# A change to a kernel

A Trainium2 kernel in raw Bass. Each change is traced through the code before it is run; then its result is given, and at the end why.

## The inputs

From the reference program:

~~~python
kernel_name = 'mk_conv_attn_hybrid_d4_conv_nchw128_r4_ca248a'
~~~

The reference program's inputs, by name, type and shape:

~~~text
x: float32 [16, 32, 16, 16]
L0_conv_A: float32 [16, 16]
L0_conv_Bm: float32 [16, 64]
L0_conv_Cm: float32 [64, 16]
L0_conv_D: float32 [64]
L0_conv_W_in: float32 [64, 32]
L0_conv_b_in: float32 [64]
L0_conv_W_out: float32 [32, 64]
L0_conv_b_out: float32 [32]
L0_conv_gamma: float32 [32]
L0_conv_beta: float32 [32]
L1_conv_w1: float32 [16, 32]
L1_conv_b1: float32 [16]
L1_conv_a1: float32 []
L1_conv_w2: float32 [16, 32]
L1_conv_b2: float32 [16]
L1_conv_a2: float32 []
L1_conv_wa: float32 [32, 32]
L1_conv_ba: float32 [32]
L1_conv_aa: float32 []
L2_attn_wq: float32 [32, 32]
L2_attn_wk: float32 [32, 32]
L2_attn_wv: float32 [32, 32]
L2_attn_wo: float32 [32, 32]
L2_attn_lora_A_q: float32 [8, 32]
L2_attn_lora_B_q: float32 [32, 8]
L2_attn_lora_A_k: float32 [8, 32]
L2_attn_lora_B_k: float32 [32, 8]
L2_attn_lora_A_v: float32 [8, 32]
L2_attn_lora_B_v: float32 [32, 8]
L2_ffn_W: float32 [32, 32]
L2_ffn_V: float32 [32, 32]
L2_ffn_gamma: float32 [32]
L2_ffn_beta: float32 [32]
L3_attn_fwd_in_proj: float32 [32, 164]
L3_attn_fwd_conv_w: float32 [96, 4]
L3_attn_fwd_conv_b: float32 [96]
L3_attn_fwd_A_log: float32 [4]
L3_attn_fwd_dt_bias: float32 [4]
L3_attn_fwd_D: float32 [4]
L3_attn_fwd_norm_w: float32 [64]
L3_attn_fwd_out_proj: float32 [64, 32]
L3_attn_bwd_in_proj: float32 [32, 164]
L3_attn_bwd_conv_w: float32 [96, 4]
L3_attn_bwd_conv_b: float32 [96]
L3_attn_bwd_A_log: float32 [4]
L3_attn_bwd_dt_bias: float32 [4]
L3_attn_bwd_D: float32 [4]
L3_attn_bwd_norm_w: float32 [64]
L3_attn_bwd_out_proj: float32 [64, 32]
L3_ffn_ffn_w1: float32 [33, 19, 32, 128]
L3_ffn_ffn_b1: float32 [33, 19, 128]
L3_ffn_ffn_w2: float32 [33, 19, 128, 32]
L3_ffn_ffn_b2: float32 [33, 19, 32]
L3_ffn_wq: float32 [33, 19, 32, 32]
L3_ffn_wk: float32 [33, 19, 32, 32]
L3_ffn_wv: float32 [33, 19, 32, 32]
L3_ffn_wo: float32 [33, 19, 32, 32]
L3_ffn_attn_mask: bool [33, 19]
L3_ffn_ffn_mask: bool [33, 19]
~~~

## The kernel

This version passes the check below. Parts that the changes do not touch are left out, as marked.

~~~python
from contextlib import ExitStack
import numpy as np
import concourse.bass as bass
from concourse import mybir
ALU = mybir.AluOpType
ACT = mybir.ActivationFunctionType
F32 = mybir.dt.float32
BF16 = mybir.dt.bfloat16
U32 = mybir.dt.uint32
I32 = mybir.dt.int32
AX = mybir.AxisListType.X
P = 128
B, C, T = 16, 32, 256
G = P // C
J = B // G
N = J * T
HALF = N // 2
TT = T // P
HEADS = 4
HD = C // HEADS
E2 = 2 * C
NS = 16
PH = E2 // HEADS
K = 4
NB, NOPS, HID = 33, 19, 128
ARENA = 29696
STATES = B * (T + 1)
BANKS = 8
STEP_BANK = HALF // B
assert BANKS * STEP_BANK == T
UNITS = 3 * B
STEPS = (4, 3, 3)
assert np.prod(STEPS) >= NB
EPS = 1e-5
MASKED = -1e30
ROWS = 2 * G * HEADS
WEIGHTS = [
    ("ident", P), ("centre", P), ("avg_by_group", G), ("block", P), ("eps", 1), ("one", 1),
    ("L0_W_in", P), ("L0_BmT", P), ("L0_AT", P), ("L0_Cm", P), ("L0_W_outT", P),
    ("L0_D", 1), ("L0_b_in", 1), ("L0_W_inT", E2), ("L0_beta", 1), ("L0_gamma", 1), ("L0_b_out", 1),
# ... lines 41 to 53 left out
COL = {}
NW = 0
# ... lines 56 to 58 left out
CONSTS = [("identb", P), ("zeros", P), ("mask_above", P), ("mask_below", P), ("zeros2", P)]
CCOL = {}
NC = 0
# ... lines 62 to 64 left out
def hybrid_block(nc, x, weights, consts, w1, b1, w2, b2, wq, wk, wv, wo, attn_mask, ffn_mask, out):
    with ExitStack() as ctx:
        def sb(name, shape, dt=F32):
            return ctx.enter_context(nc.sbuf_tensor(name, shape, dt))
        class Signals(dict):
            def __missing__(self, what):
                self[what] = ctx.enter_context(nc.semaphore("s_" + what.replace(" ", "_")))
                return self[what]
        s = Signals()
        class Chain:
            def __init__(self, eng, sem):
                self.eng, self.sem, self.n = eng, sem, 0
            def __call__(self, ins):
                self.n += 1
                ins.then_inc(self.sem, 1)
                self.eng.wait_ge(self.sem, self.n)
        ps = ctx.enter_context(nc.psum_tensor("ps", [P, 8, HALF], F32))
        wsb = sb("wsb", [P, NW])
        csb = sb("csb", [P, NC], BF16)
        def W(name, rows=P):
            at, w = COL[name]
            return wsb[0:rows, at:at + w]
        def CB(name, rows=P):
            at, w = CCOL[name]
            return csb[0:rows, at:at + w]
        def CB_pair(first, second):
            assert CCOL[first][0] + CCOL[first][1] == CCOL[second][0]
            return csb[:, CCOL[first][0]:CCOL[second][0] + CCOL[second][1]]
        def banks(a, b):
            return ps[:, a:b, :].rearrange("p a b -> p (a b)")
        X = sb("X", [P, N])
        xc = sb("xc", [P, N])
        sq = sb("sq", [P, N])
        sigma = sb("sigma", [P, J * TT * G])
        xn = sb("xn", [P, N])
        u_w = sb("u_w", [P, P])
# ... lines 101 to 107 left out
        mv = sb("mv", [P, J, 2])
        rstd = sb("rstd", [P, J])
        prob = sb("prob", [P, 2, 3 * HALF])
        prob6 = prob[:].rearrange("p a (b c) -> p (a b) c", c=HALF)
        oat = sb("oat", [P, N])
        lora = sb("lora", [P, 3, P])
# ... lines 114 to 118 left out
            def __init__(self):
                self.at = 0
            def __call__(self, *dims):
                n = int(np.prod(dims))
                v = arena[:, self.at:self.at + n]
                self.at += n
                assert self.at <= ARENA - STATES
                names = " ".join("abcd"[:len(dims)])
                if len(dims) == 1:
                    return v
                return v.rearrange(f"p ({names}) -> p {names}", **dict(zip("abcd", dims)))
# ... lines 130 to 144 left out
        fst = sb("fst", [P, 8])
# ... lines 146 to 170 left out
        Xj = X[:].rearrange("p (j t) -> p j t", j=J)
        def halves(t):
            return [t[:, h * HALF:(h + 1) * HALF] for h in range(2)]
        def norm_tensor(pe, n):
            for h in range(2):
                pe.wait_ge(s["X ready"], n + 1)
                nc.tensor.matmul(ps[:, h, :], W("centre"), halves(X)[h], start=True, stop=True).then_inc(s["centred"], 1)
            for h in range(2):
                pe.wait_ge(s["squares"], 2 * n + h + 1)
                for jt in range(h * 4, h * 4 + 4):
                    mm = nc.tensor.matmul(ps[:, 6 + h, jt * G:(jt + 1) * G], sq[:, jt * P:(jt + 1) * P], W("avg_by_group"),
                                          start=True, stop=True)
                mm.then_inc(s["variance"], 1)
            for h in range(2):
                pe.wait_ge(s["1/sigma"], 2 * n + h + 1)
                for jt in range(h * 4, h * 4 + 4):
                    mm = nc.tensor.matmul(ps[:, 2 + h, (jt % 4) * P:(jt % 4 + 1) * P],
                                          sq[:, jt * P:(jt + 1) * P], W("ident"),
                                          start=True, stop=True)
                mm.then_inc(s["1/sigma rows"], 1)
        def norm_vector(dve, n):
            for h in range(2):
                dve.wait_ge(s["squares"], 2 * n + h + 1)
                nc.vector.tensor_copy(halves(xc)[h], ps[:, h, :]).then_inc(s["centred copy"], 1)
            for h in range(2):
                dve.wait_ge(s["sigma"], 2 * n + h + 1)
                cols = sigma[:, h * 4 * G:(h + 1) * 4 * G]
                nc.vector.reciprocal(cols, cols).then_inc(s["1/sigma by token"], 1)
                dve.wait_ge(s["1/sigma by token"], 2 * n + h + 1)
                nc.vector.tensor_copy(halves(sq)[h].rearrange("p (a c) -> p a c", c=C),
                                      cols.unsqueeze(2).to_broadcast([P, 4 * G, C])).then_inc(s["1/sigma"], 1)
            for h in range(2):
                dve.wait_ge(s["1/sigma rows"], 2 * n + h + 1)
                dve.wait_ge(s["centred copy"], 2 * n + h + 1)
                nc.vector.tensor_tensor(halves(xn)[h], halves(xc)[h], ps[:, 2 + h, :], ALU.mult).then_inc(s["normalised"], 1)
        def norm_scalar(act, n):
            act.preload_act_table(ACT.Sqrt)
            for h in range(2):
                act.wait_ge(s["centred"], 2 * n + h + 1)
                nc.scalar.activation(halves(sq)[h], ps[:, h, :], ACT.Square).then_inc(s["squares"], 1)
            for h in range(2):
                act.wait_ge(s["variance"], 2 * n + h + 1)
                cols = slice(h * 4 * G, (h + 1) * 4 * G)
                nc.scalar.activation(sigma[:, cols], ps[:, 6 + h, cols], ACT.Sqrt, bias=W("eps")).then_inc(s["sigma"], 1)
        xnj = xn[:].rearrange("p (j t) -> p j t", j=J)
        def bank_fill(n, k, g, rows, w_in):
            mm = nc.tensor.matmul(ps[0:rows, k, g * P:(g + 1) * P], w_in[:, C * g:C * g + rows],
                                  xnj[:, :, STEP_BANK * k:STEP_BANK * (k + 1)], start=(g == 0), stop=True, skip_group_check=True)
            if g == G - 1:
                mm.then_inc(s["bank filled"], 1)
        def bank_out(k, g, rows, w_out):
            mm = nc.tensor.matmul(ps[C * g:C * g + C, k, 0:P], w_out, states[0:rows, g, :, STEP_BANK * k + 1:STEP_BANK * (k + 1) + 1],
                                  start=True, stop=True)
            if g == G - 1:
                mm.then_inc(s["bank out"], 1)
        def step_columns(k, rows, t):
            return ps[0:rows, k, :].rearrange("p (b t) -> p b t", t=STEP_BANK)[:, :, t]
        def recur_tensor(pe, n, rows, w_in, w_state, w_out):
            for t in range(T):
                k, r = t // STEP_BANK, t % STEP_BANK
                if r == 0 and n == 0:
                    pe.wait_ge(s["bank biased"], k + 1)
                if t > 0:
                    pe.wait_ge(s["state"], n * T + t)
                nc.tensor.matmul(step_columns(k, rows, r), w_state, states[0:rows, :, :, t].rearrange("p g j -> p (g j)"),
                                 start=False, stop=True, skip_group_check=True).then_inc(s["pre-state"], 1)
                if k > 0 and r in (4, 7, 10, 13):
                    bank_out(k - 1, (r - 4) // 3, rows, w_out)
                if k < BANKS - 1 and r in (17, 20, 23, 26):
                    if n == 0 and k + 1 == 6 and r == 17:
                        pe.wait_ge(s["L0 skip added"], 2)
                    if n == 1 and STEP_BANK * (k + 1) == P and r == 17:
                        pe.wait_ge(s["F input"], 2)
                    bank_fill(n, k + 1, (r - 17) // 3, rows, w_in)
            pe.wait_ge(s["state"], (n + 1) * T)
            for g in range(G):
                bank_out(BANKS - 1, g, rows, w_out)
        def recur_scalar(act, n, rows, func):
            for t in range(T):
                act.wait_ge(s["pre-state"], n * T + t + 1)
                nc.scalar.activation(states[0:rows, :, :, t + 1].rearrange("p g j -> p (g j)"),
                                     step_columns(t // STEP_BANK, rows, t % STEP_BANK), func).then_inc(s["state"], 1)
        def add_bank_out(dve, n, k):
            dve.wait_ge(s["bank out"], BANKS * n + k + 1)
            cols = Xj[:, :, STEP_BANK * k:STEP_BANK * (k + 1)]
            return nc.vector.tensor_tensor(cols, cols, ps[:, k, 0:P].rearrange("p (j t) -> p j t", j=J), ALU.add)
        def gate(dve, link, d, j):
            dve.wait_ge(s["M products"], 3 * B * d + 12 * (j + 1))
            link(nc.vector.scalar_tensor_tensor(yg[:, j, :], xf[:, j, :], W(("fwd", "bwd")[d] + "_D"), ps[:, 6 + j % 2, :],
                                                ALU.mult, ALU.add))
            dve.wait_ge(s["M z"], 4 * (d + 1))
            nc.vector.tensor_tensor(yg[:, j, :], yg[:, j, :], zf[:, j, :], ALU.mult).then_inc(s["M y"], 1)
        def decay_part(link, d, part):
            rows, dst = cs[ROWS * d:ROWS * (d + 1), :, :], c3[ROWS * part:ROWS * (part + 1), :, :]
            link(nc.vector.tensor_copy(dst, rows))
            if part < 2:
                link(nc.vector.tensor_tensor(rows, rows, dst, ALU.subtract))
        def decay_operand(d, k):
            sums = c3[:, :, 1 - d:1 - d + T]
            if k < G:
                return nc.vector.tensor_scalar(key_side[d][k // 2][:, k % 2, :].rearrange("p (j t) -> p j t", j=J), sums,
                                               W("key_rows")[:, k:k + 1], W("query_ones")[:, k:k + 1], ALU.mult, ALU.add)
            h = k - G
            return nc.vector.tensor_scalar(query_side[d][:, h, :].rearrange("p (j t) -> p j t", j=J), sums,
                                           W("query_rows")[:, h:h + 1], W("key_minus_ones")[:, h:h + 1], ALU.mult, ALU.add)
# ... lines 276 to 327 left out
        M_BLOCKS = (((0, 0), (0, 1), (1, 1)), ((0, 0), (1, 0), (1, 1)))
        block = ctx.enter_context(nc.Block())
# ... lines 330 to 345 left out
            def attention(i, op, n):
                for m, w in enumerate((wq, wk, wv, wo)):
                    sp.dma_start(w4[:, m, :], w[bass.ds(i, 1), bass.ds(op, 1), :, :].rearrange("a b c d -> (a b) c d")
                                 .to_broadcast([G, C, C])).then_inc(s["R attention weights"], 16)
            def feed_forward(i, op, n, step):
                at = (bass.ds(i, 1), bass.ds(op, 1))
                sp.dma_start(w1s, w1[at[0], at[1], :, :].rearrange("a b c d -> (a b) c d").to_broadcast([G, C, HID]))\
                    .then_inc(s["R first weights"], 16)
                sp.wait_ge(s["R ffn written"], n * 2)
                sp.dma_start(b1s, b1[at[0], at[1], :].rearrange("a b (c d) -> (a b c) d", d=1)).then_inc(s["R ffn weights"], 16)
                sp.dma_start(w2s, w2[at[0], at[1], :, :].rearrange("a b c d -> (a b c) d")).then_inc(s["R ffn weights"], 16)
                sp.dma_start(b2s, b2[at[0], at[1], :].rearrange("a b (c d) -> (a b) c d", d=1).to_broadcast([G, C, 1]))\
                    .then_inc(s["R ffn weights"], 16)
# ... lines 359 to 363 left out
        def _(pe):
# ... lines 365 to 367 left out
            nc.tensor.matmul(ps[0:E2, 5, 0:1], W("L0_W_inT", C), W("L0_beta", C), start=True, stop=True).then_inc(s["L0 folds"], 1)
            pe.wait_ge(s["L0 z bias"], 1)
            nc.tensor.matmul(ps[:, 4, 2 * P:3 * P], W("L0_W_in", E2), d_wout[:], start=True, stop=True)
            nc.tensor.matmul(ps[:, 5, 2:3], W("L0_BmT", E2), z_b[:], start=True, stop=True)
            nc.tensor.matmul(ps[:, 5, 1:2], d_wout[:], z_b[:], start=True, stop=True).then_inc(s["L0 folds"], 1)
            norm_tensor(pe, 0)
            pe.wait_ge(s["L0 weights"], 1)
            pe.wait_ge(s["normalised"], 2)
            for g in range(G):
                bank_fill(0, 0, g, NS, u_w[:])
            for h in range(2):
                nc.tensor.matmul(ps[:, 6 + h, :], g2[:], halves(xn)[h], start=True, stop=True).then_inc(s["L0 skip"], 1)
            recur_tensor(pe, 0, NS, u_w[:], W("L0_AT", NS)[:, 0:NS], g1[0:NS, 0:C])
            pe.wait_ge(s["weights loaded"], 16)
            for i, w in enumerate("qkv"):
                mm = nc.tensor.matmul(ps[:, 0, i * P:(i + 1) * P], W("L2_A_" + w, HD), W(f"L2_B_{w}T", HD), start=True, stop=True)
            mm.then_inc(s["lora products"], 1)
            pe.wait_ge(s["gn done"], 1)
            for i, w in enumerate(("L1_w2T", "L1_w1T", "L1_waT")):
                for h in range(2):
                    nc.tensor.matmul(ps[:, 2 * i + h, :], W(w), halves(xn)[h], start=True, stop=True).then_inc(s["L1 proj"], 1)
            queries = pm[:, 1, :].rearrange("p (j t) -> p j t", j=J)
            pe.wait_ge(s["L1 prelu"], 2)
# ... lines 391 to 444 left out
            for u in range(UNITS + 5):
# ... lines 446 to 488 left out
                if u >= 7 and (u - 7) % 3 == 0:
                    b = (u - 7) // 3
                    pe.wait_ge(s["L2 attended"], b + 1)
                    nc.tensor.matmul(ps[C * (b % G):C * (b % G) + C, 6 + b % 2, T:2 * T], W("L2_wo_by_head"),
                                     oat[:, (b % G) * T:(b % G + 1) * T], start=True, stop=True).then_inc(s["L2 out"], 1)
            norm_tensor(pe, 2)
            pe.wait_ge(s["normalised"], 6)
            for h in range(2):
                nc.tensor.matmul(ps[:, 4 + h, :], W("F_WT"), halves(xn)[h], start=True, stop=True).then_inc(s["F proj"], 1)
            pe.wait_ge(s["F row stats"], 1)
            nc.tensor.matmul(ps[:, 6, 0:2], W("avg_g"), fst[:, 0:2], start=True, stop=True).then_inc(s["F stats"], 1)
            pe.wait_ge(s["F input"], 1)
            for g in range(G):
                bank_fill(1, 0, g, C, W("ident"))
            recur_tensor(pe, 1, C, W("ident"), W("F_VT", C)[:, 0:C], W("ident", C)[:, 0:C])
            norm_tensor(pe, 3)
            pe.wait_ge(s["normalised"], 8)
            for h in range(2):
                mm = nc.tensor.matmul(ps[0:2 * ROWS, 4 + h, :], W("M_dtW"), halves(xn)[h], start=True, stop=True)
            mm.then_inc(s["M dt proj"], 1)
            def project_x(d):
                off = (K - 1) * d
                for gp in range(2):
                    for h in range(2):
                        for gl in range(2):
                            mm = nc.tensor.matmul(ps[E2 * gl:E2 * (gl + 1), 2 * gp + h, :], wx[:, d, :],
                                                  xs[:, 2 * h:2 * h + 2, 2 * gp + gl, off:off + T], start=True, stop=True)
                        mm.then_inc(s["M x proj"], 1)
            def project_z(d):
                for gp in range(2):
                    for h in range(2):
                        nc.tensor.matmul(ps[:, 2 * gp + h, :], W(("fwd", "bwd")[d] + "_z")[:, gp * P:(gp + 1) * P], halves(xn)[h],
                                         start=True, stop=True).then_inc(s["M z proj"], 1)
            def project_out(d):
                pe.wait_ge(s["M squares"], J * (d + 1))
                for bank, lhs, rhs, done in ((4, W("avg_e"), zf, s["M mean squares"]), (6, wout[:, d, :], yg, s["M out"])):
                    for h in range(2):
                        for gp in range(2):
                            mm = nc.tensor.matmul(ps[2 * C * gp:2 * C * (gp + 1), bank + h, :], lhs,
                                                  rhs[:, 2 * h:2 * h + 2, gp * T:(gp + 1) * T], start=True, stop=True)
                        mm.then_inc(done, 1)
# ... lines 530 to 674 left out
            def feed_forward(i, op, n, step):
                for k in range(2 * G):
                    if k >= 4:
                        done = s["R relu scalar"] if k % 2 == 0 else s["R relu vector"]
                        pe.wait_ge(done, n * 4 + (k - 4) // 2 + 1)
                    if k < G:
                        pe.wait_ge(s["R first weights spread"], n * G + (k + 1))
                    nc.tensor.matmul(ps[:, k % 4, :], w1z[:, k % G, :], halves(xn)[k // G], start=True, stop=True)\
                        .then_inc(s["R hidden"], 1)
                    if k in (5, 7):
                        h = (k - 5) // 2
                        pe.wait_ge(s["R ffn weights"], n * 48 + 48)
                        for name in ("R relu scalar", "R relu vector"):
                            pe.wait_ge(s[name], n * 4 + (2 * h + 2))
                        for g in range(G):
                            nc.tensor.matmul(ps[C * g:C * g + C, 4 + h, :], w2s, hidden[:, G * h + g, :], start=True, stop=True)\
                                .then_inc(s["R ffn out"], 1)
            routed("tensor", pe, attention, feed_forward)
        @block.scalar
        def _(act):
            norm_scalar(act, 0)
            act.preload_act_table(ACT.Tanh)
            recur_scalar(act, 0, NS, ACT.Tanh)
            act.wait_ge(s["gn stats"], 1)
            nc.scalar.activation(rstd[:], mv[:, :, 1], ACT.Sqrt, bias=W("eps")).then_inc(s["gn sigma"], 1)
            for i, bias in enumerate(("L1_b2", "L1_b1", "L1_ba")):
                act.wait_ge(s["L1 proj"], 2 * i + 2)
                nc.scalar.activation(pr[:, i, :], ps[:, 2 * i:2 * i + 2, :].rearrange("p a b -> p (a b)"), ACT.Identity,
                                     bias=W(bias)).then_inc(s["L1 biased"], 1)
            act.preload_act_table(ACT.Exp)
            for b in range(B + 2):
                if b < B:
                    act.wait_ge(s["L1 minus max"], b + 1)
# ... lines 708 to 713 left out
                if b == 1:
                    act.wait_ge(s["values turned"], 1)
                    nc.scalar.activation(vt[:].rearrange("p a b -> p (a b)"), banks(6, 8), ACT.Copy).then_inc(s["values by token"], 1)
                if b >= 2:
                    v = b - 2
# ... lines 719 to 724 left out
            def keys_scalar(g):
                for h in range(HEADS):
                    gh = g * HEADS + h
                    ins = nc.scalar.activation(kz[:, gh, :, :].rearrange("p j t -> p (j t)"), qk[:, 1, :], ACT.Copy,
                                               scale=W("head_mask")[:, gh:gh + 1])
                ins.then_inc(s["L2 keys scalar"], 1)
            keys_scalar(0)
            act.wait_ge(s["L2 proj"], 5)
            nc.scalar.activation(vt[:].rearrange("p a b -> p (a b)"), banks(0, 2), ACT.Copy).then_inc(s["L2 values by token"], 1)
            act.preload_act_table(ACT.Exp)
            for u in range(UNITS + 2):
                if u == 1:
                    keys_scalar(2)
# ... lines 738 to 753 left out
                    nc.scalar.activation(prob6[:, v % 6, :], ps[:, 3 + v % 3, :], ACT.Copy).then_inc(s["L2 turned saved"], 1)
            norm_scalar(act, 2)
            act.wait_ge(s["F variance"], 1)
            nc.scalar.activation(fst[:, 3:4], fst[:, 3:4], ACT.Sqrt, bias=W("eps")).then_inc(s["F sigma"], 1)
            act.preload_act_table(ACT.Sigmoid)
            recur_scalar(act, 1, C, ACT.Sigmoid)
            norm_scalar(act, 3)
            rows = 2 * ROWS
            act.wait_ge(s["M dt steps"], 1)
            nc.scalar.activation(drow[0:rows, 1, :], drow[0:rows, 1, :], ACT.Exp).then_inc(s["M dt exp"], 1)
            nc.scalar.activation(fst[0:rows, 4:5], W("M_A_log", rows), ACT.Exp).then_inc(s["M dt exp"], 1)
            act.wait_ge(s["M dt exp"], 1)
            nc.scalar.activation(drow[0:rows, 1, :], drow[0:rows, 1, :], ACT.Ln, bias=W("one", rows)).then_inc(s["M dt log"], 1)
            act.preload_act_table(ACT.Silu)
            def gates(d):
                for k in range(4):
                    gp, h = k // 2, k % 2
                    act.wait_ge(s["M z proj"], 4 * d + k + 1)
                    nc.scalar.activation(zf[:, 2 * h:2 * h + 2, gp * T:(gp + 1) * T],
                                         ps[:, k, :].rearrange("p (j t) -> p j t", j=2), ACT.Silu).then_inc(s["M z"], 1)
            def sigmas(d):
                for h in range(2):
                    act.wait_ge(s["M mean squares"], 2 * d + h + 1)
                    nc.scalar.activation(halves(oat)[h], halves(oat)[h] if d == 0 else ps[:, 4 + h, :], ACT.Sqrt, bias=W("eps"))\
                        .then_inc(s["M sigma"], 1)
            def squares(d, j):
                act.wait_ge(s["M y"], J * d + j + 1)
                nc.scalar.activation(zf[:, j, :], yg[:, j, :], ACT.Square).then_inc(s["M squares"], 1)
            gates(0)
            for d in range(2):
# ... lines 784 to 792 left out
                if d == 0:
                    act.wait_ge(s["M dt turned"], 1)
                    nc.scalar.activation(dtt.rearrange("p a b -> p (a b)"), ps[:, 6, :], ACT.Copy).then_inc(s["M dt by token"], 1)
                if d == 1:
                    for h in range(2):
                        act.wait_ge(s["M mean squares"], h + 1)
                        nc.scalar.activation(halves(oat)[h], ps[:, 4 + h, :], ACT.Copy).then_inc(s["M mean squares saved"], 1)
                act.wait_ge(s["M bc"], 2 * d + 1)
                nc.scalar.activation(bp, banks(4, 6), ACT.Silu, bias=W(name + "_bB")).then_inc(s["M B"], 1)
                act.wait_ge(s["M bc"], 2 * d + 2)
                nc.scalar.activation(cp, banks(6, 8), ACT.Silu, bias=W(name + "_bC")).then_inc(s["M C"], 1)
                if d == 1:
                    gates(1)
                act.preload_act_table(ACT.Exp)
                for n in range(3 * B):
                    count = 3 * B * d + n
                    act.wait_ge(s["M exponent"], count + 1)
                    if count >= 3:
                        act.wait_ge(s["M gram"], count - 2)
                    nc.scalar.activation(decay[:, n % 3, :], ps[:, n % 4, :], ACT.Exp).then_inc(s["M decay"], 1)
                    if n % 12 == 6 and n > 12:
                        squares(d, n // 12 - 1)
                    if d == 1 and n == 2:
                        act.wait_ge(s["M mean squares saved"], 2)
                        sigmas(0)
                        act.preload_act_table(ACT.Exp)
                squares(d, J - 1)
                act.preload_act_table(ACT.Silu if d == 0 else ACT.Sqrt)
            act.wait_ge(s["M forward added"], 1)
            sigmas(1)
            norm_scalar(act, 4)
            def attention(i, op, n):
                for m, dst in enumerate((rq[:, 0, :], rq[:, 1, :], oat[:])):
                    act.wait_ge(s["R proj"], n * 3 + (m + 1))
                    nc.scalar.activation(dst, banks(2 * m, 2 * m + 2), ACT.Copy).then_inc(s["R copied"], 1)
                act.wait_ge(s["R values turned"], n + 1)
                nc.scalar.activation(vt[:].rearrange("p a b -> p (a b)"), banks(6, 8), ACT.Copy).then_inc(s["R values by token"], 1)
                for b in range(B):
                    act.wait_ge(s["R scores T"], n * B + (b + 1))
                    if b >= 2:
                        act.wait_ge(s["R pv"], n * B + (b - 1))
                    nc.scalar.activation(prob[:, b % 2, 0:HALF], ps[:, b % 4, :], ACT.Exp, scale=C ** -0.5).then_inc(s["R exp"], 1)
            def feed_forward(i, op, n, step):
                act.preload_act_table(ACT.Relu)
                act.wait_ge(s["R ffn weights"], n * 48 + 48)
                for k in range(0, 2 * G, 2):
                    act.wait_ge(s["R hidden"], n * 8 + (k + 1))
                    nc.scalar.activation(hidden[:, k, :], ps[:, k % 4, :], ACT.Relu, bias=b1s).then_inc(s["R relu scalar"], 1)
            routed("scalar", act, attention, feed_forward)
        @block.vector
        def _(dve):
# ... lines 844 to 851 left out
            nc.vector.scalar_tensor_tensor(u_w[:], ps[:, 4, 0:P], W("L0_gamma"), W("block"), ALU.mult, ALU.mult)
            nc.vector.tensor_tensor(g1[:], W("block"), ps[:, 4, P:2 * P], ALU.mult).then_inc(s["L0 z bias"], 1)
            dve.wait_ge(s["L0 folds"], 2)
            nc.vector.scalar_tensor_tensor(g2[:], ps[:, 4, 2 * P:3 * P], W("L0_gamma"), W("block"), ALU.mult, ALU.mult)
            nc.vector.tensor_copy(u_b[:], ps[:, 5, 2:3])
            nc.vector.tensor_tensor(o_b[:], W("L0_b_out"), ps[:, 5, 1:2], ALU.add).then_inc(s["L0 weights"], 1)
            norm_vector(dve, 0)
            def bias_bank(k):
                dve.wait_ge(s["bank filled"], k + 1)
                nc.vector.tensor_scalar(ps[0:NS, k, :], ps[0:NS, k, :], u_b[0:NS], None, ALU.add).then_inc(s["bank biased"], 1)
            bias_bank(0)
            for h in range(2):
# ... lines 864 to 886 left out
            for j in range(J):
                ins = nc.vector.bn_aggr(mv[:, j, :], bn6[:, j, :])
            ins.then_inc(s["gn stats"], 1)
            dve.wait_ge(s["lora products"], 1)
            nc.vector.tensor_copy(lora[:].rearrange("p a b -> p (a b)"), ps[:, 0, 0:3 * P])
            dve.wait_ge(s["gn sigma"], 1)
            link(nc.vector.reciprocal(rstd[:], rstd[:]))
            for j in range(J):
                ins = nc.vector.tensor_scalar(xn[:, j * T:(j + 1) * T], Xj[:, j, :], mv[:, j, 0:1], rstd[:, j:j + 1],
                                              ALU.subtract, ALU.mult)
            ins.then_inc(s["gn done"], 1)
            for i, w in enumerate("qkv"):
                link(nc.vector.scalar_tensor_tensor(wqkv[:, i, :], lora[:, i, :], 2.0,
# ... lines 900 to 907 left out
            def prelu(i, slope):
                dve.wait_ge(s["L1 biased"], i + 1)
                link(nc.vector.tensor_scalar(pm[:, i, :], pr[:, i, :], 0.0, W(slope), ALU.min, ALU.mult))
                nc.vector.scalar_tensor_tensor(pm[:, i, :], pr[:, i, :], 0.0, pm[:, i, :], ALU.max, ALU.add)\
                    .then_inc(s["L1 prelu"], 1)
# ... lines 913 to 949 left out
            def keys_vector(g):
                for h in range(HEADS):
                    gh = g * HEADS + h
                    ins = nc.vector.tensor_scalar(kz[:, gh, :, :].rearrange("p j t -> p (j t)"), qk[:, 1, :],
                                                  W("head_mask")[:, gh:gh + 1], None, ALU.mult)
                ins.then_inc(s["L2 keys"], 1)
            for u in range(UNITS + 6):
# ... lines 957 to 976 left out
                if u >= 6 and (u - 6) % 3 == 0 and (u - 6) // 3 < B:
                    b = (u - 6) // 3
                    dve.wait_ge(s["L2 pv"], b + 1)
                    if b >= G:
                        dve.wait_ge(s["L2 out"], b - G + 1)
                    nc.vector.tensor_copy(oat[:, (b % G) * T:(b % G + 1) * T], ps[:, 6 + b % 2, 0:T]).then_inc(s["L2 attended"], 1)
                if u >= 8 and (u - 8) % 3 == 0:
                    b = (u - 8) // 3
                    dve.wait_ge(s["L2 out"], b + 1)
                    rows = X[C * (b % G):C * (b % G) + C, (b // G) * T:(b // G + 1) * T]
                    ins = nc.vector.tensor_tensor(rows, rows, ps[C * (b % G):C * (b % G) + C, 6 + b % 2, T:2 * T], ALU.add)
                    ins.then_inc(s["L2 added"] if b < B - 1 else s["X ready"], 1)
            norm_vector(dve, 2)
            for h in range(2):
# ... lines 991 to 998 left out
            link(nc.vector.tensor_tensor(fst[:, 4:5], fst[:, 2:3], fst[:, 2:3], ALU.mult))
            nc.vector.tensor_tensor(fst[:, 3:4], fst[:, 3:4], fst[:, 4:5], ALU.subtract).then_inc(s["F variance"], 1)
            dve.wait_ge(s["F sigma"], 1)
            link(nc.vector.reciprocal(fst[:, 3:4], fst[:, 3:4]))
            link(nc.vector.tensor_tensor(fst[:, 5:6], fst[:, 3:4], W("F_gamma"), ALU.mult))
            link(nc.vector.tensor_tensor(fst[:, 6:7], fst[:, 2:3], fst[:, 5:6], ALU.mult))
            link(nc.vector.tensor_tensor(fst[:, 6:7], W("F_beta"), fst[:, 6:7], ALU.subtract))
# ... lines 1006 to 1049 left out
            for d, name in enumerate(("fwd", "bwd")):
# ... lines 1051 to 1054 left out
                def times_dt(q):
                    dve.wait_ge(s["M x turned"], 4 * d + q + 1)
                    for i in range(2):
                        ins = nc.vector.tensor_tensor(
                            xdt[:, 2 * q:2 * q + 2].rearrange("p a g (q i) e -> p a (g q) (i e)", i=2)
                            [:, :, :, i * (C + PH):i * (C + PH) + PH],
                            ps[:, q, :].rearrange("p (a r e) -> p a r e", a=2, e=2 * PH)[:, :, :, i * PH:(i + 1) * PH],
                            dtt[:, 2 * q:2 * q + 2, :].rearrange("p a (r i) -> p a r i", i=2)
                            [:, :, d * ROWS // 2:d * ROWS // 2 + 2 * G, i:i + 1].to_broadcast([P, 2, 2 * G, PH]), ALU.mult)
                    return ins
                def split_b(g):
                    nc.vector.tensor_scalar(bz[:, g, :, :].rearrange("p j t -> p (j t)"), bp, W("group_mask")[:, g:g + 1],
                                            None, ALU.mult).then_inc(s["M B split"], 1)
# ... lines 1068 to 1073 left out
                for n in range(3 * B):
# ... lines 1075 to 1095 left out
                    if d == 1 and n % 12 == 8:
                        dve.wait_ge(s["M sigma"], 2)
                        cols = slice((n // 12) * T, (n // 12 + 1) * T)
                        link(nc.vector.reciprocal(oat[:, cols], oat[:, cols]))
                        link(nc.vector.tensor_tensor(projected[:, cols], projected[:, cols], oat[:, cols], ALU.mult))
                        ins = nc.vector.tensor_tensor(X[:, cols], X[:, cols], projected[:, cols], ALU.add)
                        if n == 44:
                            ins.then_inc(s["M forward added"], 1)
                gate(dve, link, d, J - 1)
            for h in range(2):
                dve.wait_ge(s["M sigma"], 2 + h + 1)
                link(nc.vector.reciprocal(halves(oat)[h], halves(oat)[h]))
                dve.wait_ge(s["M out"], 2 + h + 1)
                link(nc.vector.tensor_tensor(halves(oat)[h], halves(oat)[h], ps[:, 6 + h, :], ALU.mult))
                ins = nc.vector.tensor_tensor(halves(X)[h], halves(X)[h], halves(oat)[h], ALU.add)
            ins.then_inc(s["X ready"], 1)
            norm_vector(dve, 4)
            dve.wait_ge(s["normalised"], 10)
            picks = s["first of tokens"]
            def pick(n):
                nc.vector.transpose(h0[:], xn[0:C, 0:C]).then_inc(picks, 1)
                dve.wait_ge(picks, n * 3 + 1)
                dve.sem_inc(s["vector pick step"], 1)
                nc.vector.max(best[:], h0[0:1, 0:NOPS]).then_inc(picks, 1)
                dve.wait_ge(picks, n * 3 + 2)
                dve.sem_inc(s["vector pick step"], 1)
                nc.vector.max_index(op_at[:], best[:], h0[0:1, 0:NOPS]).then_inc(picks, 1)
                dve.wait_ge(picks, n * 3 + 3)
                nc.vector.memset(h0[0:1, 0:1], 0.0).then_inc(s["op picked"], 1)
# ... lines 1125 to 1156 left out
            def feed_forward(i, op, n, step):
                dve.wait_ge(s["R first weights"], n * 16 + 16)
                for g in range(G):
                    nc.vector.tensor_scalar(w1z[:, g, :], w1s, W("group_mask")[:, g:g + 1], None, ALU.mult)\
                        .then_inc(s["R first weights spread"], 1)
                dve.wait_ge(s["R ffn weights"], n * 48 + 48)
                def out_half(h):
                    dve.wait_ge(s["R ffn out"], n * 8 + 4 * (h + 1))
                    nc.vector.tensor_scalar(halves(xn)[h], ps[:, 4 + h, :], b2s, None, ALU.add).then_inc(s["R ffn written"], 1)
                for k in range(1, 2 * G, 2):
                    if k == 2 * G - 1:
                        out_half(0)
                        dve.wait_ge(s["R ffn written"], n * 2 + 1)
                        pick(step)
                    dve.wait_ge(s["R hidden"], n * 8 + (k + 1))
                    nc.vector.tensor_scalar(hidden[:, k, :], ps[:, k % 4, :], b1s, 0.0, ALU.add, ALU.max)\
                        .then_inc(s["R relu vector"], 1)
                out_half(1)
                dve.wait_ge(s["R ffn written"], n * 2 + 2)
# ... lines 1176 to 1178 left out
def _grouped(w):
    out = np.zeros((P, P), np.float32)
    for g in range(G):
        out[C * g:C * g + w.shape[0], C * g:C * g + w.shape[1]] = w
    return out
def _slots(v):
    out = np.zeros(v.shape[:-1] + (G, C), np.float32)
    out[..., :, :v.shape[-1]] = v[..., None, :]
    return out.reshape(v.shape[:-1] + (P,))
def _pack(a):
    w = np.zeros((P, NW), np.float32)
    def put(name, v):
        at, width = COL[name]
        v = np.asarray(v, np.float32)
        if v.ndim == 1:
            v = v[:, None]
        assert v.shape[1] == width, (name, v.shape)
        w[:v.shape[0], at:at + width] = v
# ... lines 1197 to 1202 left out
    put("avg_g", np.tile(np.eye(C), (G, G)) / G)
# ... lines 1204 to 1212 left out
    put("L0_W_in", np.tile(a["L0_conv_W_in"], (1, G)))
# ... lines 1214 to 1216 left out
    put("L0_W_outT", np.tile(a["L0_conv_W_out"].T, (1, G)))
# ... lines 1218 to 1221 left out
    put("L0_gamma", np.tile(a["L0_conv_gamma"], G))
    put("L0_b_out", np.tile(a["L0_conv_b_out"], G))
# ... lines 1224 to 1232 left out
    for n in "qkv":
        put(f"L2_A_{n}", np.tile(a["L2_attn_lora_A_" + n], (1, G)))
        put(f"L2_B_{n}T", np.tile(a["L2_attn_lora_B_" + n].T, (1, G)))
    freq = (1.0 / np.float32(10000.0) ** (np.arange(0, HD, 2, dtype=np.float32) / HD)).astype(np.float32)
    angle = np.arange(T, dtype=np.float32)[:, None] * freq[None, :]
    put("cos", np.tile(np.repeat(np.cos(angle), 2, axis=1).T, (P // HD, 1)))
    put("sin", np.tile(np.repeat(np.sin(angle), 2, axis=1).T, (P // HD, 1)))
    put("F_WT", _grouped(a["L2_ffn_W"].T))
    put("F_VT", _grouped(a["L2_ffn_V"].T))
    put("F_gamma", np.tile(a["L2_ffn_gamma"], G))
    put("F_beta", np.tile(a["L2_ffn_beta"], G))
    dtw, dtb, alog = (np.zeros(n + (2, 2, G, HEADS), np.float32) for n in ((P,), (), ()))
    for d, name in enumerate(("fwd", "bwd")):
        m = {k: a[f"L3_attn_{name}_{k}"] for k in ("in_proj", "conv_w", "conv_b", "A_log", "dt_bias", "D", "norm_w", "out_proj")}
        taps = m["conv_w"].T if d == 0 else m["conv_w"].T[::-1]
        put(name + "_proj", np.tile(m["in_proj"][:, E2:2 * E2 + 2 * NS], (K, 1)))
# ... lines 1249 to 1253 left out
        put(name + "_bx", np.tile(m["conv_b"][:E2], 2))
        put(name + "_bB", _slots(m["conv_b"][E2:E2 + NS]))
        put(name + "_bC", _slots(m["conv_b"][E2 + NS:]))
        put(name + "_D", np.tile(np.repeat(m["D"], PH), 2))
        put(name + "_norm", np.tile(m["norm_w"], 2))
# ... lines 1259 to 1268 left out
    use, group, head = (v.reshape(-1) for v in np.meshgrid(range(2), range(G), range(HEADS), indexing="ij"))
    of_group, of_head = group[:, None] == np.arange(G), head[:, None] == np.arange(HEADS)
    for name, v in (("key_rows", of_group * use[:, None]), ("query_ones", of_group * (1 - use[:, None])),
                    ("query_rows", of_head * (1 - use[:, None])), ("key_minus_ones", -1 * of_head * use[:, None])):
        put(name, np.tile(v, (3, 1)))
    put("avg_e", np.repeat(np.repeat(np.eye(2), E2, axis=0), C, axis=1) / E2)
    return w
def _pack_consts(dtype):
    c = np.zeros((P, NC), np.float32)
    def put(name, v):
        at, width = CCOL[name]
        c[:v.shape[0], at:at + width] = v
    r = np.arange(P)
    put("identb", np.eye(P))
    put("mask_above", np.where(r[None, :] > r[:, None], MASKED, 0))
    put("mask_below", np.where(r[None, :] < r[:, None], MASKED, 0))
    return c.astype(dtype)
def _words(mask):
    padded = np.zeros(mask.shape + (4,), np.uint8)
    padded[..., 0] = mask.view(np.uint8)
    return padded.view(np.int32)[..., 0]
def kernel(**inputs):
# ... lines 1291 to 1303 left out
    args = {k: nc.dram_tensor(k, v.shape, mybir.dt.from_np(v.dtype), kind="ExternalInput").ap() for k, v in arrays.items()}
    args["out"] = nc.dram_tensor("out", (B, C, 16, 16), F32, kind="ExternalOutput").ap()
# ... lines 1306 to 1308 left out
~~~

## The check

Each version is built for the chip and then run in the instruction-level simulator with its race detector on. The run must end, and the outputs must be finite and agree with the reference within bounds. A version can fail by a data race, a semaphore race, a deadlock, NaN or inf, wrong values, a read of memory that it has not written, or a refusal by the build. The simulator fills memory that was never written with NaN and refuses most reads of bytes that still belong to an earlier tile. The race detector takes semaphore waits and drains, with what follows from them, as order. Queue order serves between TensorE's matmuls and transposes, except in the row-tile case below; on another engine it does not order a compute instruction's write after an earlier compute instruction's read, whatever the distance. It also counts as data races, when nothing orders them, two engines on one PSUM bank and 32-partition quadrant, reads included; two matmuls from different row tiles of one tiling mode into one bank and quadrant; and two Pool instructions in which different Q7 cores both read or both write the same 16 partitions, the cores being counted from each operand's start partition. A wait on an engine's compute instruction covers its earlier compute instructions. Most reads of SBUF or PSUM bytes last written under another tensor's name are refused, padding included.

## Change 1, to the kernel above

~~~diff
--- before.py
+++ after.py
@@ -177,41 +177,21 @@
                 nc.tensor.matmul(ps[:, h, :], W("centre"), halves(X)[h], start=True, stop=True).then_inc(s["centred"], 1)
             for h in range(2):
                 pe.wait_ge(s["squares"], 2 * n + h + 1)
-                for jt in range(h * 4, h * 4 + 4):
-                    mm = nc.tensor.matmul(ps[:, 6 + h, jt * G:(jt + 1) * G], sq[:, jt * P:(jt + 1) * P], W("avg_by_group"),
-                                          start=True, stop=True)
-                mm.then_inc(s["variance"], 1)
-            for h in range(2):
-                pe.wait_ge(s["1/sigma"], 2 * n + h + 1)
-                for jt in range(h * 4, h * 4 + 4):
-                    mm = nc.tensor.matmul(ps[:, 2 + h, (jt % 4) * P:(jt % 4 + 1) * P],
-                                          sq[:, jt * P:(jt + 1) * P], W("ident"),
-                                          start=True, stop=True)
-                mm.then_inc(s["1/sigma rows"], 1)
+                nc.tensor.matmul(ps[:, 6 + h, :], W("block"), halves(sq)[h], start=True, stop=True).then_inc(s["variance"], 1)
         def norm_vector(dve, n):
             for h in range(2):
-                dve.wait_ge(s["squares"], 2 * n + h + 1)
-                nc.vector.tensor_copy(halves(xc)[h], ps[:, h, :]).then_inc(s["centred copy"], 1)
-            for h in range(2):
-                dve.wait_ge(s["sigma"], 2 * n + h + 1)
-                cols = sigma[:, h * 4 * G:(h + 1) * 4 * G]
-                nc.vector.reciprocal(cols, cols).then_inc(s["1/sigma by token"], 1)
-                dve.wait_ge(s["1/sigma by token"], 2 * n + h + 1)
-                nc.vector.tensor_copy(halves(sq)[h].rearrange("p (a c) -> p a c", c=C),
-                                      cols.unsqueeze(2).to_broadcast([P, 4 * G, C])).then_inc(s["1/sigma"], 1)
-            for h in range(2):
-                dve.wait_ge(s["1/sigma rows"], 2 * n + h + 1)
-                dve.wait_ge(s["centred copy"], 2 * n + h + 1)
-                nc.vector.tensor_tensor(halves(xn)[h], halves(xc)[h], ps[:, 2 + h, :], ALU.mult).then_inc(s["normalised"], 1)
+                dve.wait_ge(s["1/sigma"], 2 * n + h + 1)
+                nc.vector.tensor_tensor(halves(xn)[h], halves(sq)[h], ps[:, h, :], ALU.mult).then_inc(s["normalised"], 1)
         def norm_scalar(act, n):
-            act.preload_act_table(ACT.Sqrt)
+            act.preload_act_table(ACT.Ln)
             for h in range(2):
                 act.wait_ge(s["centred"], 2 * n + h + 1)
-                nc.scalar.activation(halves(sq)[h], ps[:, h, :], ACT.Square).then_inc(s["squares"], 1)
+                nc.scalar.activation(halves(sq)[h], ps[:, h, :], ACT.Square, scale=C ** -0.5).then_inc(s["squares"], 1)
             for h in range(2):
                 act.wait_ge(s["variance"], 2 * n + h + 1)
-                cols = slice(h * 4 * G, (h + 1) * 4 * G)
-                nc.scalar.activation(sigma[:, cols], ps[:, 6 + h, cols], ACT.Sqrt, bias=W("eps")).then_inc(s["sigma"], 1)
+                nc.scalar.activation(halves(sq)[h], ps[:, 6 + h, :], ACT.Ln, bias=W("eps")).then_inc(s["log variance"], 1)
+                act.wait_ge(s["log variance"], 2 * n + h + 1)
+                nc.scalar.activation(halves(sq)[h], halves(sq)[h], ACT.Exp, scale=-0.5).then_inc(s["1/sigma"], 1)
         xnj = xn[:].rearrange("p (j t) -> p j t", j=J)
         def bank_fill(n, k, g, rows, w_in):
             mm = nc.tensor.matmul(ps[0:rows, k, g * P:(g + 1) * P], w_in[:, C * g:C * g + rows],
@@ -695,13 +675,15 @@
             norm_scalar(act, 0)
             act.preload_act_table(ACT.Tanh)
             recur_scalar(act, 0, NS, ACT.Tanh)
+            act.preload_act_table(ACT.Ln)
             act.wait_ge(s["gn stats"], 1)
-            nc.scalar.activation(rstd[:], mv[:, :, 1], ACT.Sqrt, bias=W("eps")).then_inc(s["gn sigma"], 1)
+            nc.scalar.activation(rstd[:], mv[:, :, 1], ACT.Ln, bias=W("eps")).then_inc(s["gn log"], 1)
+            act.wait_ge(s["gn log"], 1)
+            nc.scalar.activation(rstd[:], rstd[:], ACT.Exp, scale=-0.5).then_inc(s["gn sigma"], 1)
             for i, bias in enumerate(("L1_b2", "L1_b1", "L1_ba")):
                 act.wait_ge(s["L1 proj"], 2 * i + 2)
                 nc.scalar.activation(pr[:, i, :], ps[:, 2 * i:2 * i + 2, :].rearrange("p a b -> p (a b)"), ACT.Identity,
                                      bias=W(bias)).then_inc(s["L1 biased"], 1)
-            act.preload_act_table(ACT.Exp)
             for b in range(B + 2):
                 if b < B:
                     act.wait_ge(s["L1 minus max"], b + 1)
@@ -731,7 +713,6 @@
             keys_scalar(0)
             act.wait_ge(s["L2 proj"], 5)
             nc.scalar.activation(vt[:].rearrange("p a b -> p (a b)"), banks(0, 2), ACT.Copy).then_inc(s["L2 values by token"], 1)
-            act.preload_act_table(ACT.Exp)
             for u in range(UNITS + 2):
                 if u == 1:
                     keys_scalar(2)
@@ -754,7 +735,9 @@
                     nc.scalar.activation(prob6[:, v % 6, :], ps[:, 3 + v % 3, :], ACT.Copy).then_inc(s["L2 turned saved"], 1)
             norm_scalar(act, 2)
             act.wait_ge(s["F variance"], 1)
-            nc.scalar.activation(fst[:, 3:4], fst[:, 3:4], ACT.Sqrt, bias=W("eps")).then_inc(s["F sigma"], 1)
+            nc.scalar.activation(fst[:, 3:4], fst[:, 3:4], ACT.Ln, bias=W("eps")).then_inc(s["F log"], 1)
+            act.wait_ge(s["F log"], 1)
+            nc.scalar.activation(fst[:, 3:4], fst[:, 3:4], ACT.Exp, scale=-0.5).then_inc(s["F sigma"], 1)
             act.preload_act_table(ACT.Sigmoid)
             recur_scalar(act, 1, C, ACT.Sigmoid)
             norm_scalar(act, 3)
@@ -774,8 +757,10 @@
             def sigmas(d):
                 for h in range(2):
                     act.wait_ge(s["M mean squares"], 2 * d + h + 1)
-                    nc.scalar.activation(halves(oat)[h], halves(oat)[h] if d == 0 else ps[:, 4 + h, :], ACT.Sqrt, bias=W("eps"))\
-                        .then_inc(s["M sigma"], 1)
+                    nc.scalar.activation(halves(oat)[h], halves(oat)[h] if d == 0 else ps[:, 4 + h, :], ACT.Ln, bias=W("eps"))\
+                        .then_inc(s["M log"], 1)
+                    act.wait_ge(s["M log"], 2 * d + h + 1)
+                    nc.scalar.activation(halves(oat)[h], halves(oat)[h], ACT.Exp, scale=-0.5).then_inc(s["M sigma"], 1)
             def squares(d, j):
                 act.wait_ge(s["M y"], J * d + j + 1)
                 nc.scalar.activation(zf[:, j, :], yg[:, j, :], ACT.Square).then_inc(s["M squares"], 1)
@@ -803,7 +788,7 @@
                 nc.scalar.activation(cp, banks(6, 8), ACT.Silu, bias=W(name + "_bC")).then_inc(s["M C"], 1)
                 if d == 1:
                     gates(1)
-                act.preload_act_table(ACT.Exp)
+                act.preload_act_table(ACT.Ln)
                 for n in range(3 * B):
                     count = 3 * B * d + n
                     act.wait_ge(s["M exponent"], count + 1)
@@ -815,9 +800,9 @@
                     if d == 1 and n == 2:
                         act.wait_ge(s["M mean squares saved"], 2)
                         sigmas(0)
-                        act.preload_act_table(ACT.Exp)
                 squares(d, J - 1)
-                act.preload_act_table(ACT.Silu if d == 0 else ACT.Sqrt)
+                if d == 0:
+                    act.preload_act_table(ACT.Silu)
             act.wait_ge(s["M forward added"], 1)
             sigmas(1)
             norm_scalar(act, 4)
@@ -890,7 +875,6 @@
             dve.wait_ge(s["lora products"], 1)
             nc.vector.tensor_copy(lora[:].rearrange("p a b -> p (a b)"), ps[:, 0, 0:3 * P])
             dve.wait_ge(s["gn sigma"], 1)
-            link(nc.vector.reciprocal(rstd[:], rstd[:]))
             for j in range(J):
                 ins = nc.vector.tensor_scalar(xn[:, j * T:(j + 1) * T], Xj[:, j, :], mv[:, j, 0:1], rstd[:, j:j + 1],
                                               ALU.subtract, ALU.mult)
@@ -999,7 +983,6 @@
             link(nc.vector.tensor_tensor(fst[:, 4:5], fst[:, 2:3], fst[:, 2:3], ALU.mult))
             nc.vector.tensor_tensor(fst[:, 3:4], fst[:, 3:4], fst[:, 4:5], ALU.subtract).then_inc(s["F variance"], 1)
             dve.wait_ge(s["F sigma"], 1)
-            link(nc.vector.reciprocal(fst[:, 3:4], fst[:, 3:4]))
             link(nc.vector.tensor_tensor(fst[:, 5:6], fst[:, 3:4], W("F_gamma"), ALU.mult))
             link(nc.vector.tensor_tensor(fst[:, 6:7], fst[:, 2:3], fst[:, 5:6], ALU.mult))
             link(nc.vector.tensor_tensor(fst[:, 6:7], W("F_beta"), fst[:, 6:7], ALU.subtract))
@@ -1096,7 +1079,6 @@
                     if d == 1 and n % 12 == 8:
                         dve.wait_ge(s["M sigma"], 2)
                         cols = slice((n // 12) * T, (n // 12 + 1) * T)
-                        link(nc.vector.reciprocal(oat[:, cols], oat[:, cols]))
                         link(nc.vector.tensor_tensor(projected[:, cols], projected[:, cols], oat[:, cols], ALU.mult))
                         ins = nc.vector.tensor_tensor(X[:, cols], X[:, cols], projected[:, cols], ALU.add)
                         if n == 44:
@@ -1104,7 +1086,6 @@
                 gate(dve, link, d, J - 1)
             for h in range(2):
                 dve.wait_ge(s["M sigma"], 2 + h + 1)
-                link(nc.vector.reciprocal(halves(oat)[h], halves(oat)[h]))
                 dve.wait_ge(s["M out"], 2 + h + 1)
                 link(nc.vector.tensor_tensor(halves(oat)[h], halves(oat)[h], ps[:, 6 + h, :], ALU.mult))
                 ins = nc.vector.tensor_tensor(halves(X)[h], halves(X)[h], halves(oat)[h], ALU.add)
~~~

### Trace

1. The diff, in order.
 - norm_tensor: one variance matmul per half with W("block") into all of bank 6+h; the matmuls into banks 2 and 3 go.
 - norm_vector: the copy to xc, the reciprocal, the broadcast into sq and the semaphores "centred copy" and "1/sigma by token" go; xn = sq * ps[:, h, :] after "1/sigma".
 - norm_scalar: Square with scale C ** -0.5, then Ln of bank 6+h into sq, then Exp in place; new semaphore "log variance".
 - Group norm on ACT: Ln and Exp into rstd; new "gn log".
 - F: Ln and Exp on fst[:, 3:4]; new "F log".
 - sigmas(d): Ln and Exp on oat; new "M log".
 - Table preloads moved or dropped.
 - DVE: four linked reciprocals removed (rstd, fst, and oat twice).

2. Norm arithmetic. Square gives (x·32^-0.5)² = x²/32. "block" serves as a multiplicative mask in `W("L0_gamma"), W("block"), ALU.mult, ALU.mult`, which suits ones within each 32-row group; its packing line is left out. The matmul then sums 32 rows, giving the variance on every row of the group. Exp(-0.5·Ln(v + eps)) is 1/sigma. HALF = 512 fp32 fills one 2 KiB bank exactly. The values stay as before.

3. Norm semaphores, n = 0. PE issues centre h=0,1 ("centred" 1,2). ACT squares both ("squares" 1,2). PE makes variance 1 and 2. ACT waits variance 1, Ln, waits log variance 1, Exp ("1/sigma" 1), then the same with 2. DVE waits 1/sigma 1 and 2, and raises normalised to 2. No wait precedes its producer. For n = 2 the waits are 5 and 6; the surviving `pe.wait_ge(s["normalised"], 6)` already counted on an n = 1 call, which lies in left-out lines. For n = 4 they are 9 and 10. No cycle.

4. Can Ln overwrite sq while PE reads it? `act.wait_ge(s["variance"], 2 * n + h + 1)` waits for the matmul that reads that half; the other half is different bytes. Can the next norm's Square overwrite sq while DVE multiplies? Square waits "centred", PE waits "X ready", and DVE raises that after the multiply in its queue. The wait on that later instruction covers the multiply.

5. Banks 0 and 1 are now held until normalised. At n = 0 PE refills bank 0 only after `pe.wait_ge(s["normalised"], 2)`; n = 2 and 3 wait 6 and 8. ACT's Square and DVE's multiply on one bank are ordered through squares, variance and 1/sigma. Banks 6 and 7: at n = 2 the DVE adds from them end in "X ready"; at n = 4 the "M out" reads precede "X ready". For n = 1 and the routed steps the lines are left out.

6. Which DVE self-waits went with the norm block? The "1/sigma by token" and "centred copy" waits used to cover earlier DVE work such as `nc.vector.tensor_copy(u_b[:], ps[:, 5, 2:3])`. Is u_b still ordered before bias_bank? The copy precedes the "L0 weights" increment; PE waits `s["L0 weights"], 1` before bank_fill, and DVE waits "bank filled" 1. That chain covers u_b. An xn write now follows "1/sigma", hence variance, hence earlier PE reads of xn.

7. Group norm on ACT. "gn stats" orders mv; "gn log" orders Ln before Exp; DVE waits "gn sigma" 1. rstd itself is ordered and has the right value without the reciprocal.

8. The removed `link(nc.vector.reciprocal(rstd[:], rstd[:]))` carried a wait: Chain does `ins.then_inc(self.sem, 1)` and `self.eng.wait_ge(self.sem, self.n)`, so DVE stalled until the reciprocal, and everything before it, was done. Directly before stands
 `nc.vector.tensor_copy(lora[:].rearrange("p a b -> p (a b)"), ps[:, 0, 0:3 * P])`
 with no increment. After it come four tensor_scalars into xn, the last raising "gn done", and then
 `link(nc.vector.scalar_tensor_tensor(wqkv[:, i, :], lora[:, i, :], 2.0,`
 Does anything else order the lora read after the lora write?

9. Candidates in turn. `dve.wait_ge(s["lora products"], 1)` stands before the copy. `dve.wait_ge(s["gn sigma"], 1)` stands after it, but gn sigma comes from ACT, which waited gn stats, raised by the bn_aggr before the copy; no path runs from the copy to it. "gn done" is raised by the last tensor_scalar, yet DVE does not wait on it before the first wqkv instruction; PE does. The link around the wqkv instruction waits after that instruction, so i = 0 is exposed, while its wait covers i = 1 and 2. The lines from the copy to the lora operand are printed without a gap.

10. Does DVE queue order serve? The Trainium skill's VectorE page says the DRAIN between ops does not make a same-engine read-after-write safe without a semaphore; it also reports that one intervening op removed the stale read on silicon. Four ops intervene here, so hardware values might survive. The check's detector, however, takes waits and drains as order, and excepts queue order only for TensorE. Between the copy's write of lora[:, 0, :] and the i = 0 read there is neither. The passing version had the reciprocal's wait at exactly this spot.

11. The other removed links. fst: column 3 comes from ACT under "F sigma", raised after "F variance", a later DVE instruction than the column 4 and 2 work; ordered. oat at n % 12 == 8: projected is written in left-out lines; whether an intervening link covers it cannot be read here. Final oat: the linked multiply covers earlier X writes before the X add, and "M forward added" precedes sigmas(1) overwriting oat.

12. sigmas: for d = 0 Ln in place waits "M mean squares saved"; M log waits run 1, 2, 3, 4, and M sigma counts match DVE's 2, 3, 4. Preloads alter table residency; Ln and Exp share a set on the Trainium skill's ScalarE page.

13. Weighing: the norm rewrite, counts and numerics close. The unordered lora write and read on VectorE is met on every schedule, early in L1, before any other open question. The forecast is a data race on lora.

Verdict before the run: it fails with a data race (chance of passing: 10 in 100).

### Result

The version failed with a data race.

~~~text
RaceCondition: Single-core race (core 0)
READ(lora) without proper synchronization with prior op WRITE(lora) which is DVE instruction #107, but this READ is only synchronized with DVE instructions through #106.
Prior Instruction I-6465 : DVE TensorCopy wait:S[s_lora_products]>=1 out=[dt.float32@lora_set:[[384, 128], [1, 384]]] in=[dt.float32@ps_set:[[4096, 128], [1, 384]]] 
Current Instruction I-6471 : DVE TensorScalarPtr out=[dt.float32@wqkv_set:[[384, 128], [1, 128]]] in=[dt.float32@lora_set:[[384, 128], [1, 128]], 2, dt.float32@wsb_set+260:[[4932, 128], [1, 128]]] op0=AluOpType.mult reverse0=False op1=AluOpType.mult reverse1=False apply_transpose=False is_tensor_scalar_addr=False is_scalar_tensor_tensor=True is_tensor_tensor_scan=False negate_second_output=False  update:S[s_vector_step]++1
~~~

## Trying a fix

Steps 8 to 10 found this fault. DVE instruction #107 is the `lora` copy, I-6465, without an increment; I-6471 is the first `wqkv` instruction, synchronised only through #106. The copy needs its own increment and a wait, and `link` gives both before any read of `lora`.

~~~diff
--- before.py
+++ after.py
@@ -874,5 +874,5 @@
             ins.then_inc(s["gn stats"], 1)
             dve.wait_ge(s["lora products"], 1)
-            nc.vector.tensor_copy(lora[:].rearrange("p a b -> p (a b)"), ps[:, 0, 0:3 * P])
+            link(nc.vector.tensor_copy(lora[:].rearrange("p a b -> p (a b)"), ps[:, 0, 0:3 * P]))
             dve.wait_ge(s["gn sigma"], 1)
             for j in range(J):
~~~

The wait in `link` now follows the copy, so all three reads of `lora` are ordered. It waits only for the copy, whose producer does not depend on later DVE work, so no cycle arises, and Chain counts for itself. The open risk is a second fault hidden so far: the write of `projected`, in left-out lines, may have leaned on the removed reciprocal link. The Ln and Exp rounding is a smaller risk. Chance of passing: 77 in 100.

The patched version passed the check.

The run confirms that the wait on the `lora` copy removes the reported race and that the check finds no second fault; the version was not run on a chip. The patch cures the fault and keeps all of change 1. An increment on the copy itself is one way and not a need: a wait on a later DVE instruction, before the first read of `lora`, covers the copy too. The forecast's doubt about `projected` guessed at left-out lines; the run reported no race there.

## Why change 1 failed

The deciding rule is the check's: on VectorE only waits and drains, with what follows from them, are order, and queue order is none. A wait on an engine's compute instruction covers its earlier compute instructions. Before change 1 the wait of the linked `rstd` reciprocal therefore covered the unsignalled copy just ahead of it.

On a chip, likely only the checker objects: the VectorE page measured stale same-engine reads, but says one intervening DVE op removes them, and four intervene here. That is a measurement, not a guarantee; not run on a chip.

The trace in hindsight. Steps 8 to 10 decided it, and they hold. J = 16 / 4 = 4, so four tensor_scalars is right.

Step 2 rested on the unseen packing of "block", step 5 on unseen lines for n = 1 and the routed steps, and step 11 on unseen writes of `projected`. The patched version leaves all of those as change 1 made them and passes, so the check finds no fault there, although the lines themselves cannot be read here.

To carry over. When an edit deletes an instruction wrapped in an increment-and-wait helper, list the earlier reads and writes whose order rested on its wait. For each later access that conflicts with one of them, find other order that the check accepts: another wait or a drain, or what follows from them.
